# A change to a kernel

A Trainium2 kernel in raw Bass. Each change is traced through the code before it is run; then its result is given, and at the end why.

## The inputs

From the reference program:

~~~python
kernel_name = 'mk_prb_d1_jaxref_r4_488456'
_drawn_inputs = setup_inputs
def setup_inputs(seed: int=0):
    np.random.seed(seed)
    _w = jnp.asarray
    def _L0_attn_setup():
        import jax, jax.numpy as jnp
        import numpy as np
        B, L, D = (4, 1024, 256)
        LN_EPS = 1e-05
        SCAN_EPS = 1e-08
        key = jax.random.key(seed)
        ks = jax.random.split(key, 5)
        s = 1.0 / np.sqrt(D)
        return {'X': jax.random.normal(ks[0], (B, L, D), dtype=jnp.float32), 'Wa': jax.random.normal(ks[1], (D, D), dtype=jnp.float32) * s, 'ba': jnp.zeros((D,), dtype=jnp.float32), 'Wb': jax.random.normal(ks[2], (D, D), dtype=jnp.float32) * s, 'bb': jnp.zeros((D,), dtype=jnp.float32), 'Wc': jax.random.normal(ks[3], (D, D), dtype=jnp.float32) * s, 'bc': jnp.zeros((D,), dtype=jnp.float32), 'gamma': jnp.ones((D,), dtype=jnp.float32), 'beta': jnp.zeros((D,), dtype=jnp.float32), 'h0': jax.random.normal(ks[4], (1, D), dtype=jnp.float32)}
    _L0_attn_in = _L0_attn_setup()
    def _L0_ffn_setup():
        import jax, jax.numpy as jnp
        import numpy as np
        EMB = 256
        FF = 4 * EMB
        def _ternary(w):
            scale = jnp.maximum(jnp.mean(jnp.abs(w)), 1e-08)
            w_t = jnp.clip(jnp.round(w / scale), -1.0, 1.0)
            return w + jax.lax.stop_gradient(w_t - w)
        key = jax.random.key(seed)
        kx, k1, k2, kb1, kb2 = jax.random.split(key, 5)
        x = jax.random.normal(kx, (4, 512, EMB), dtype=jnp.float32)
        lim1 = 1.0 / np.sqrt(EMB)
        lim2 = 1.0 / np.sqrt(FF)
        W1 = jax.random.uniform(k1, (FF, EMB), jnp.float32, -lim1, lim1)
        b1 = jax.random.uniform(kb1, (FF,), jnp.float32, -lim1, lim1)
        W2 = jax.random.uniform(k2, (EMB, FF), jnp.float32, -lim2, lim2)
        b2 = jax.random.uniform(kb2, (EMB,), jnp.float32, -lim2, lim2)
        return {'x': x, 'W1': W1, 'b1': b1, 'W2': W2, 'b2': b2}
    _L0_ffn_in = _L0_ffn_setup()
    _d = {'L0_attn_X': _L0_attn_in['X'], 'L0_attn_Wa': _L0_attn_in['Wa'], 'L0_attn_ba': _L0_attn_in['ba'], 'L0_attn_Wb': _L0_attn_in['Wb'], 'L0_attn_bb': _L0_attn_in['bb'], 'L0_attn_Wc': _L0_attn_in['Wc'], 'L0_attn_bc': _L0_attn_in['bc'], 'L0_attn_gamma': _L0_attn_in['gamma'], 'L0_attn_beta': _L0_attn_in['beta'], 'L0_attn_h0': _L0_attn_in['h0'], 'L0_ffn_W1': _L0_ffn_in['W1'], 'L0_ffn_b1': _L0_ffn_in['b1'], 'L0_ffn_W2': _L0_ffn_in['W2'], 'L0_ffn_b2': _L0_ffn_in['b2']}
    _x0 = _d['L0_attn_X']
    _d['L0_attn_X'] = jax.random.normal(jax.random.fold_in(jax.random.key(seed), 1), (4, 1024, 256), dtype=_x0.dtype)
    del _x0
    return _d
def setup_inputs(seed=0):
    import zlib
    import numpy as np
    out = dict(_drawn_inputs(seed))
    spreads = {'L0_attn_ba': (0.0, 0.8),
     'L0_attn_bb': (0.0, 2.0),
     'L0_attn_bc': (0.0, 2.0),
     'L0_attn_gamma': (1.0, 0.6),
     'L0_attn_beta': (0.0, 0.8)}
    factors = {'L0_attn_Wa': 8.0,
     'L0_attn_Wb': 8.0,
     'L0_attn_Wc': 8.0,
     'L0_attn_h0': 39.373,
     'L0_ffn_b1': 24.272,
     'L0_ffn_b2': 64.0}
    for name, (base, spread) in spreads.items():
        noise = np.random.default_rng([zlib.crc32(name.encode()), seed]).standard_normal(out[name].shape)
        drawn = base * np.exp(spread * noise) if base else spread * noise
        out[name] = jnp.asarray(drawn.astype(out[name].dtype))
    for name, factor in factors.items():
        out[name] = (out[name] * factor).astype(out[name].dtype)
    return out
~~~

## The kernel

This version passes the check below. Parts that the changes do not touch are left out, as marked.

~~~python
from contextlib import ExitStack
import concourse.bass as bass
from concourse import mybir
P = 128
ALU = mybir.AluOpType
ACT = mybir.ActivationFunctionType
AXIS = mybir.AxisListType
F32 = mybir.dt.float32
F16 = mybir.dt.float16
LN_EPS = 1e-5
SCAN_EPS = 1e-8
TERNARY_EPS = 1e-8
ROW_SCALE = 2.0**10
WEIGHT_SCALE = 2.0**6
PROJ_SCALE = ROW_SCALE * WEIGHT_SCALE
LOG_FLOOR = 2.0**-63
ROUNDER = 1.5 * 2.0**23
G_BUFFERS = 5
PIECES = 4
def build(nc, X, Wa, ba, Wb, bb, Wc, bc, gamma, beta, h0, W1, b1, W2, b2, out):
    TILES, L, D = X.shape
    FF = W1.shape[0]
    SUBS = L // P
    KB = D // P
    FB = FF // P
    HALF = L // 2
    HSUBS = SUBS // 2
    NPROJ = 3 * KB
# ... lines 29 to 35 stand in the diff
    with ExitStack() as ctx:
        def sb(name, shape, dt=F32):
            return ctx.enter_context(nc.sbuf_tensor(name, shape, dt))
        def sem(name):
            return ctx.enter_context(nc.semaphore(name))
        slot = [ctx.enter_context(nc.psum_tensor(f"slot{i}", [P, L], F32)) for i in range(4)]
        rows = sb("rows", [P, TILES * SUBS * D])
        xn = sb("xn", [P, SUBS, D])
        zn = sb("zn", [P, SUBS, D])
# ... lines 45 to 48 left out
        x_hi = sb("x_hi", [P, SUBS, KB, P], F16)
        x_lo = sb("x_lo", [P, SUBS, KB, P], F16)
        z_hi = [sb(f"z_hi{i}", [P, SUBS, KB, P], F16) for i in range(2)]
        z_lo = [sb(f"z_lo{i}", [P, SUBS, KB, P], F16) for i in range(2)]
        gate = [sb(f"gate{i}", [P, KB, L]) for i in range(2)]
        keep = sb("keep", [P, KB, L])
        state = sb("state", [P, KB, L])
# ... lines 56 to 73 left out
        par = sb("par", [P, NPAR])
        par_scaled = sb("par_scaled", [P, NPROJ + KB])
# ... lines 76 to 82 stand in the diff
        table_probe = sb("table_probe", [P, 1])
        w_hi = sb("w_hi", [P, KB, NPROJ * P], F16)
        w_lo = sb("w_lo", [P, KB, NPROJ * P], F16)
        w1T = sb("w1T", [P, FB, KB, P], F16)
        w2T = sb("w2T", [P, FB, D], F16)
        def flat(t, a, b):
            return t[:, a:b, :].rearrange("p a b -> p (a b)")
        w_proj = flat(gelu, 0, 2)[:, 0:NPROJ * D].rearrange("p (j d) -> p j d", d=D)
        w1_rows = flat(g_hi, 0, 4).bitcast(F32)
        w1_tern = flat(g_lo, 0, 2)
# ... lines 93 to 99 stand in the diff
        par_loaded = sem("par_loaded")
        proj_loaded = [sem(f"proj_loaded{i}") for i in range(3)]
        w1_loaded = sem("w1_loaded")
        w2_loaded = [sem(f"w2_loaded{k}") for k in range(KB)]
        out_stored = sem("out_stored")
        pool_consts = sem("pool_consts")
# ... lines 106 to 108 left out
        gamma_ready = sem("gamma_ready")
        par_turned = sem("par_turned")
        par_ready = sem("par_ready")
        proj_turned = sem("proj_turned")
# ... lines 113 to 119 stand in the diff
        mean_abs = sem("mean_abs")
        mean_floored = sem("mean_floored")
        scale_ready = sem("scale_ready")
        w1_rounded = sem("w1_rounded")
        w1_ternary = sem("w1_ternary")
        w1_turned = sem("w1_turned")
        w2_rounded = sem("w2_rounded")
        w2_ternary = sem("w2_ternary")
        w2_turned = sem("w2_turned")
        bn_done = sem("bn_done")
        halves_done = sem("halves_done")
# ... lines 131 to 133 left out
        zero_placed = sem("zero_placed")
        xn_done = sem("xn_done")
        zn_done = sem("zn_done")
        residual_done = sem("residual_done")
        z_turned = sem("z_turned")
        z_hi_first = sem("z_hi_first")
        z_lo_first = sem("z_lo_first")
        x_turned = sem("x_turned")
        x_hi_first = sem("x_hi_first")
        x_lo_first = sem("x_lo_first")
# ... lines 144 to 146 left out
        x_lo_made = sem("x_lo_made")
        z_hi_turned = sem("z_hi_turned")
# ... lines 149 to 154 stand in the diff
        log_done = sem("log_done")
# ... lines 156 to 161 stand in the diff
        mixed_done = sem("mixed_done")
        up_summed = sem("up_summed")
# ... lines 164 to 169 left out
        def tile_rows(t, first, n):
            at = (t * SUBS + first) * D
            return rows[:, at:at + n * D]
        def last_block(t, s):
# ... lines 174 to 183 stand in the diff
        def _(sp):
            n = SUBS // PIECES
            for i in range(PIECES):
# ... lines 187 to 198 stand in the diff
                sp.dma_start(tile_rows(t, 0, SUBS).rearrange("p (s d) -> p s d", d=D),
                             x_rows[:, t]).then_inc(x_loaded[t], 16)
            def turn_z(t):
                for src, dst, made, turned in ((z_hi_rows, z_hi[t % 2], z_hi_made, z_hi_turned),
                                               (z_lo_rows, z_lo[t % 2], z_lo_made, z_lo_turned)):
                    sp.wait_ge(made, t)
                    if t >= 2:
                        sp.wait_ge(read_summed, KB * (t - 1))
                    sp.dma_start_transpose(dst[:].rearrange("p s k q -> p (s k) q"), src[:]).then_inc(turned, 16)
            def turn_x_part(t, src, dst, made, turned):
                sp.wait_ge(up_summed, FB * t)
                sp.wait_ge(made, t)
                sp.dma_start_transpose(dst[:].rearrange("p s k q -> p (s k) q"), src[:]).then_inc(turned, 16)
            def turn_x_hi(t):
                turn_x_part(t, x_hi_rows, x_hi, x_hi_made, x_hi_turned)
            def turn_x_lo(t):
                turn_x_part(t, x_lo_rows, x_lo, x_lo_made, x_lo_turned)
            def store(t, s0, n, done):
# ... lines 217 to 223 stand in the diff
                sp.dma_start_transpose(w1T[:, h * FB // 2:(h + 1) * FB // 2].rearrange("p f k q -> p (f k) q"),
                                       w1_tern[:, h * L:(h + 1) * L]).then_inc(w1_turned, 16)
            load_x(2)
            for k in range(KB):
                sp.wait_ge(w2_ternary, k + 1)
                sp.dma_start_transpose(w2T[:, :, k * P:(k + 1) * P], w2_tern[:, k * FF:(k + 1) * FF]
                                       ).then_inc(w2_turned, 16)
# ... lines 231 to 245 left out
            sp.wait_ge(out_stored, 16 * (PAIRS * TILES + 1))
        @block.gpsimd
        def _(pool):
            nc.gpsimd.memset(ident[:], 0.0).then_inc(ident_started, 1)
            pool.wait_ge(ident_started, 1)
            nc.gpsimd.affine_select(out=ident[:], in_=ident[:], compare_op=ALU.not_equal, fill=1.0,
                                    base=0, pattern=[[-1, P]], channel_multiplier=1).then_inc(ident_made, 1)
# ... lines 253 to 259 stand in the diff
                                        ALU.pow).then_inc(rsqrts_done, 1)
            def second_norm(t):
                pool.wait_ge(rsqrts_done, t + 2)
                pool.wait_ge(moments_done, 4 * t + 8)
                if t == 1:
                    pool.wait_ge(z_turned, 2)
# ... lines 266 to 289 left out
            def ternary(m, rows_of, tern, rounded, done):
                pool.wait_ge(scale_ready, m + 1)
                for h in range(2):
                    w = rows_of[:, h * L:(h + 1) * L]
                    nc.gpsimd.tensor_scalar(w, w, per_scale[:, m:m + 1], ROUNDER, ALU.mult, ALU.add).then_inc(rounded, 1)
# ... lines 295 to 297 left out
                    nc.gpsimd.tensor_scalar(tern[:, h * L:(h + 1) * L], w, -ROUNDER, 1.0,
                                            ALU.add, ALU.mult).then_inc(done, 1)
            def low_gelu(t, f):
                pool.wait_ge(g_hi_done, FB * t + f + 1)
                if t >= 1 and f == 0:
                    pool.wait_ge(down_summed, PAIRS * t)
                if t == 0 and f == 6:
                    pool.wait_ge(w2_turned, 16 * KB)
                nc.gpsimd.tensor_tensor(g_lo[:, f, :], gelu[:, f % G_BUFFERS, :], g_hi[:, f, :],
                                        ALU.subtract).then_inc(g_lo_done, 1)
            pool.wait_ge(pool_consts, 1)
            norm_rsqrts(0, slice(0, HSUBS), 4)
            norm_rsqrts(0, slice(HSUBS, SUBS), 8)
            pool.wait_ge(zn_done, SUBS)
# ... lines 312 to 316 left out
            for t in range(TILES):
# ... lines 318 to 321 left out
                if t + 2 < TILES:
                    norm_rsqrts(t + 2, slice(0, SUBS), 4 * t + 16)
                    second_norm(t + 2)
                if t + 1 < TILES:
                    residuals(t + 1)
        @block.scalar
# ... lines 328 to 345 stand in the diff
                nc.scalar.activation(dst[:, h * HSUBS:(h + 1) * HSUBS].rearrange("p s k q -> p (s k q)"), src[:], ACT.Copy,
                                     scale=ROW_SCALE).then_inc(done, 1)
            def magnitude_sums(i, w, out, loaded):
                act.wait_ge(loaded, 16)
                if i:
# ... lines 351 to 372 stand in the diff
                nc.scalar.activation(keep[:, e, :], keep[:, e, :], ACT.Ln, bias=log_floor[:, 0:1],
                                     scale=1.0 / SCAN_EPS).then_inc(log_done, 1)
            def keeps(t):
# ... lines 376 to 381 stand in the diff
                    act.wait_ge(z_hi_turned, 16 * (t - 1))
                nc.scalar.activation(z_hi_rows[:], zn[:].rearrange("p s d -> p (s d)"), ACT.Copy,
                                     scale=ROW_SCALE).then_inc(z_hi_made, 1)
            def high_x(t):
                act.wait_ge(xn_done, SUBS * t + SUBS)
# ... lines 387 to 389 left out
                nc.scalar.activation(x_hi_rows[:], xn[:].rearrange("p s d -> p (s d)"), ACT.Copy,
                                     scale=ROW_SCALE).then_inc(x_hi_made, 1)
            def g_high(t, f):
                act.wait_ge(gelu_done, FB * t + f + 1)
                if t >= 1 and f == 0:
                    act.wait_ge(down_summed, PAIRS * t)
                nc.scalar.copy(g_hi[:, f, :], gelu[:, f % G_BUFFERS, :]).then_inc(g_hi_done, 1)
# ... lines 397 to 410 stand in the diff
                    n = FB * t + f - G_BUFFERS + 1
                    if n > 0:
# ... lines 413 to 421 stand in the diff
                    if t >= 1 and f == 4:
                        mixed(t, 0)
                g_high(t, FB - 1)
# ... lines 425 to 434 left out
        def _(pe):
            def half_subs(half):
                return slice(half * HSUBS, (half + 1) * HSUBS)
            def turn_weights(dst, i0, i1):
                n = (i1 - i0) * KB
                for i in range(i0, i1):
# ... lines 441 to 447 stand in the diff
                for s in range(HSUBS):
                    for k in range(KB):
                        mm = nc.tensor.transpose(dst[:, (s * KB + k) * P:(s * KB + k + 1) * P],
                                                 src[:, h * HSUBS + s, k * P:(k + 1) * P], ident[:])
                mm.then_inc(turned, 1)
            def average_magnitude(i0, i1, dst):
                pe.wait_ge(abs_summed, i1)
# ... lines 455 to 467 stand in the diff
                for n, (w, z, k) in enumerate(passes):
                    for half in range(2):
                        c = slice(half * HALF, (half + 1) * HALF)
                        mm = nc.tensor.matmul(dst[:, c], w[:, k, j * P:(j + 1) * P], z[:, half_subs(half), k, :],
# ... lines 472 to 487 stand in the diff
                    nc.tensor.matmul(slot[3][:, 0:D], still[:, 0:P], still, start=True, stop=True)
# ... lines 489 to 553 stand in the diff
                    mm = nc.tensor.matmul(block_sums(t, s)[:, e * P:(e + 1) * P], state[:, e, s * P:(s + 1) * P], ident[:],
                                          start=False, stop=(e == KB - 1), is_transpose=True, skip_group_check=True)
                return mm
# ... lines 557 to 560 left out
            def project_in(t, e):
                if e == 0:
                    pe.wait_ge(decay_done, KB * t + KB)
                else:
                    pe.wait_ge(state_done, KB * t + 1)
                project(t, in_slot, KB + e).then_inc(in_summed, 1)
            def project_read(t, e):
                if e == 0:
                    pe.wait_ge(gate_done, KB * t + 2)
                else:
                    pe.wait_ge(read_done, KB * t + 1)
                project(t, read_slot, 2 * KB + e).then_inc(read_summed, 1)
            def project_gates(t):
                pe.wait_ge(z_hi_turned, 16 * t)
# ... lines 575 to 581 stand in the diff
                    if t >= 1 and f == 1:
# ... lines 583 to 589 stand in the diff
                if 1 <= t < TILES - 1:
# ... lines 591 to 593 left out
                for h in range(2):
                    pe.wait_ge(gelu_done, FB * t + FB - 1 + h)
                    if last_block(t, (h + 1) * HSUBS - 1):
                        pe.wait_ge(state_done, KB * TILES)
                    for f in range(FB):
                        pe.wait_ge(g_hi_done, FB * t + f + 1)
# ... lines 600 to 613 left out
        def _(dve):
# ... lines 615 to 623 left out
            def moments(t, g, done, c=ALL):
# ... lines 625 to 640 left out
                nc.vector.tensor_scalar(with_eps[:, t, 1, c], var[:, t, c], 1.0 + LN_EPS, LN_EPS * LN_EPS,
                                        ALU.mult, ALU.add).then_inc(moments_done, 1)
            def norm(dst, which, t, s, done):
                nc.vector.tensor_scalar(dst[:, s, :], tile_rows(t, s, 1), minus_mean[:, t, s:s + 1],
                                        rsqrts[:, t, which, s:s + 1], ALU.add, ALU.mult).then_inc(done, 1)
            def first_norm(t):
                dve.wait_ge(rsqrts_done, t + 2)
                if t == 1:
                    dve.wait_ge(x_turned, 2)
                else:
                    dve.wait_ge(x_hi_made, t - 1)
                    dve.wait_ge(x_lo_made, t - 1)
# ... lines 653 to 662 stand in the diff
                dve.wait_ge(hi_done, h + 1)
                c = slice(h * HSUBS, (h + 1) * HSUBS)
                nc.vector.scalar_tensor_tensor(lo[:, c].rearrange("p s k q -> p (s k q)"), src[:], ROW_SCALE,
                                               hi[:, c].rearrange("p s k q -> p (s k q)"),
                                               ALU.mult, ALU.subtract).then_inc(done, 1)
            def low_rows(lo, hi, of, made, made_count, turned, turned_count, done):
# ... lines 669 to 671 left out
                nc.vector.scalar_tensor_tensor(lo[:], of[:].rearrange("p s d -> p (s d)"), ROW_SCALE, hi[:],
                                               ALU.mult, ALU.subtract).then_inc(done, 1)
            def low_z(t):
                low_rows(z_lo_rows, z_hi_rows, zn, z_hi_made, t, z_lo_turned, 16 * (t - 1), z_lo_made)
# ... lines 676 to 698 stand in the diff
                dve.wait_ge(mean_floored, m + 1)
# ... lines 700 to 727 stand in the diff
                dve.wait_ge(read_summed, n)
                nc.vector.scalar_tensor_tensor(state[:, e, :], read_slot[:],
                                               bias_scaled[:, 2 * KB + e:2 * KB + e + 1], state[:, e, :],
                                               ALU.add, ALU.mult).then_inc(read_done, 1)
# ... lines 732 to 743 left out
            nc.vector.tensor_scalar(gamma_scaled[:], slot[0][:, HALF:HALF + KB], WEIGHT_SCALE, None,
                                    ALU.mult).then_inc(gamma_ready, 1)
# ... lines 746 to 748 left out
            for h in range(2):
                dve.wait_ge(rsqrts_done, h + 1)
                for s in range(h * HSUBS, (h + 1) * HSUBS):
                    norm(zn, 1, 0, s, zn_done)
# ... lines 753 to 780 stand in the diff
                else:
# ... lines 782 to 828 left out
~~~

## The check

Each version is built for the chip and then run in the instruction-level simulator with its race detector on. The run must end, and the outputs must be finite and agree with the reference within bounds. A version can fail by a data race, a semaphore race, a deadlock, NaN or inf, wrong values, a read of memory that it has not written, or a refusal by the build. The simulator fills memory that was never written with NaN and refuses most reads of bytes that still belong to an earlier tile.

## Change 1, to the kernel above

~~~diff
--- before.py
+++ after.py
@@ -29,7 +29,7 @@
     BN = 6
     PAIRS = SUBS // 2
     assert L == 1024 and KB == 2 and FB == 8 and D == 2 * P and FF == L and TILES >= 3
-    PROJ_BIAS, STATE0, B2, BETA, B1 = 0, NPROJ, NPROJ + KB, NPROJ + 2 * KB, NPROJ + 3 * KB
+    PROJ_BIAS, STATE0, B2, B1 = 0, NPROJ, NPROJ + KB, NPROJ + 2 * KB
     NPAR = B1 + FB
     x_rows = X.rearrange("b (s p) d -> p b s d", p=P)
     out_rows = out.rearrange("b (s p) d -> p b s d", p=P)
@@ -76,7 +76,9 @@
         bias_gate = sb("bias_gate", [P, KB])
         bias_scaled = sb("bias_scaled", [P, NPROJ])
         gamma_scaled = sb("gamma_scaled", [P, KB])
-        ones = sb("ones", [P, 1])
+        state_doubled = sb("state_doubled", [P, KB])
+        beta_rows = sb("beta_rows", [P, D])
+        beta_sums = sb("beta_sums", [P, NPROJ])
         abs_sums = sb("abs_sums", [P, 1 + KB])
         scales = sb("scales", [P, 2])
         per_scale = sb("per_scale", [P, 2])
@@ -93,7 +95,7 @@
         magnitudes = flat(g_lo, 4, 6)
         w2_rows = flat(gate[1], 0, 2)
         w2_tern = flat(g_lo, 6, 8)
-        w_beta = flat(state, 0, 2)[:, 0:NPROJ * D].rearrange("p (k n) -> p k n", k=KB)
+        w_beta = flat(state, 0, 2)[:, 0:NPROJ * D].rearrange("p (j d) -> p j d", d=D)
         piece_loaded = [sem(f"piece_loaded{i}") for i in range(PIECES)]
         x_loaded = [sem(f"x_loaded{i}") for i in range(TILES)]
         gamma_loaded = sem("gamma_loaded")
@@ -113,7 +115,8 @@
         proj_hi = sem("proj_hi")
         proj_lo = sem("proj_lo")
         par_scaled_made = sem("par_scaled_made")
-        beta_weighted = sem("beta_weighted")
+        beta_loaded = sem("beta_loaded")
+        state_doubled_made = sem("state_doubled_made")
         beta_summed = sem("beta_summed")
         bias_ready = sem("bias_ready")
         abs_summed = sem("abs_summed")
@@ -149,6 +152,8 @@
         z_lo_turned = sem("z_lo_turned")
         x_hi_turned = sem("x_hi_turned")
         x_lo_turned = sem("x_lo_turned")
+        first_gate_summed = sem("first_gate_summed")
+        first_gate_done = sem("first_gate_done")
         gate_summed = sem("gate_summed")
         gate_done = sem("gate_done")
         decay_done = sem("decay_done")
@@ -156,6 +161,7 @@
         keep_done = sem("keep_done")
         in_summed = sem("in_summed")
         read_summed = sem("read_summed")
+        share_done = sem("share_done")
         term_done = sem("term_done")
         state_done = sem("state_done")
         read_done = sem("read_done")
@@ -174,10 +180,14 @@
             return t == TILES - 1 and s == SUBS - 1
         def block_sums(t, s):
             return slot[2][:, 0:D] if last_block(t, s) else pair_sums(s // 2)[:, s % 2 * D:(s % 2 + 1) * D]
-        def gate_slot(t, e):
-            return slot[e] if t == 0 else slot[2 + e]
+        def first_gate(h, e):
+            return slot[e][:, 0:HALF] if h == 0 else slot[2][:, e * HALF:(e + 1) * HALF]
+        def zero_column(t):
+            return slot[0 if t == 0 else 2][:, 0:1]
         in_slot, read_slot = slot[2], slot[3]
         x_turn_slot = (slot[3], slot[1])
+        turned_first = [slot[0][:, k * D:(k + 1) * D] for k in range(KB)]
+        turned_rest = [slot[k][:, HALF:L] for k in range(KB)]
         def pair_sums(i):
             return slot[i // 2][:, i % 2 * HALF:(i % 2 + 1) * HALF]
         @block.sync
@@ -187,12 +197,11 @@
                 sp.dma_start(tile_rows(0, i * n, n).rearrange("p (s d) -> p s d", d=D),
                              x_rows[:, 0, i * n:(i + 1) * n, :]).then_inc(piece_loaded[i], 16)
             sp.dma_start(w_proj[:, 0:KB, :], Wa.rearrange("(k p) d -> p k d", p=P)).then_inc(proj_loaded[0], 16)
-            sp.wait_ge(piece_loaded[PIECES - 2], 16)
-            sp.dma_start(w1_rows.rearrange("p (f d) -> p f d", d=D),
-                         W1.rearrange("(f p) d -> p f d", p=P)).then_inc(w1_loaded, 16)
             for i, w in ((1, Wb), (2, Wc)):
                 sp.dma_start(w_proj[:, i * KB:(i + 1) * KB, :],
                              w.rearrange("(k p) d -> p k d", p=P)).then_inc(proj_loaded[i], 16)
+            sp.dma_start(w1_rows.rearrange("p (f d) -> p f d", d=D),
+                         W1.rearrange("(f p) d -> p f d", p=P)).then_inc(w1_loaded, 16)
             for k in range(KB):
                 sp.dma_start(w2_rows[:, k * FF:(k + 1) * FF], W2[k * P:(k + 1) * P, :]).then_inc(w2_loaded[k], 16)
             def load_x(t):
@@ -217,7 +226,7 @@
                 sp.wait_ge(out_done, done)
                 sp.dma_start(out_rows[:, t, s0:s0 + n, :],
                              tile_rows(t, s0, n).rearrange("p (s d) -> p s d", d=D)).then_inc(out_stored, 16)
-            sp.wait_ge(proj_loaded[2], 16)
+            sp.wait_ge(w1_loaded, 16)
             load_x(1)
             for h in range(2):
                 sp.wait_ge(w1_ternary, h + 1)
@@ -253,7 +262,6 @@
             nc.gpsimd.memset(minus_half[:], -0.5).then_inc(pool_consts, 1)
             nc.gpsimd.memset(averager[:], 1.0 / (FF * D)).then_inc(pool_consts, 1)
             nc.gpsimd.memset(log_floor[:], LOG_FLOOR).then_inc(pool_consts, 1)
-            nc.gpsimd.memset(ones[:], 1.0).then_inc(pool_consts, 1)
             def norm_rsqrts(t, c, done):
                 pool.wait_ge(moments_done, done)
                 nc.gpsimd.tensor_tensor(rsqrts[:, t, :, c], with_eps[:, t, :, c], minus_half[:, :, c],
@@ -328,18 +336,17 @@
         def _(act):
             act.dma_start(gamma_rows[:], gamma.rearrange("(k p) -> k p", p=P)).then_inc(gamma_loaded, 16)
             for at, v in ((PROJ_BIAS, ba), (PROJ_BIAS + KB, bb), (PROJ_BIAS + 2 * KB, bc),
-                          (STATE0, h0.rearrange("a d -> (a d)")), (B2, b2), (BETA, beta), (B1, b1)):
+                          (STATE0, h0.rearrange("a d -> (a d)")), (B2, b2), (B1, b1)):
                 n = v.shape[0] // P
                 act.dma_start(par_rows[at:at + n, :], v.rearrange("(k p) -> k p", p=P)).then_inc(par_loaded, 16)
+            act.dma_start(beta_rows[:], beta.rearrange("(a d) -> a d", a=1).broadcast_to([P, D])
+                          ).then_inc(beta_loaded, 16)
             act.wait_ge(pool_consts, 3)
             nc.scalar.activation(table_probe[:], log_floor[:], ACT.Sigmoid)
             def high_weights(src, j0, j1, n):
                 act.wait_ge(proj_turned, n)
-                width = (j1 - j0) * P
                 for k in range(KB):
-                    if n == 2 and k == KB - 1:
-                        act.wait_ge(beta_weighted, KB + 1)
-                    nc.scalar.activation(w_hi[:, k, j0 * P:j1 * P], src[:, k * width:(k + 1) * width], ACT.Copy,
+                    nc.scalar.activation(w_hi[:, k, j0 * P:j1 * P], src[k], ACT.Copy,
                                          scale=gamma_scaled[:, k:k + 1]).then_inc(proj_hi, 1)
             def high_first(h, turned, src, dst, done):
                 act.wait_ge(turned, h + 1)
@@ -351,22 +358,27 @@
                     act.wait_ge(abs_summed, 1)
                 nc.scalar.activation(out, w, ACT.Abs, accum_out=abs_sums[:, i:i + 1]).then_inc(abs_summed, 1)
             act.wait_ge(gamma_ready, 1)
-            high_weights(slot[0], 0, KB, 1)
+            high_weights(turned_first, 0, KB, 1)
             high_first(0, z_turned, slot[2], z_hi[0], z_hi_first)
             magnitude_sums(0, w1_rows, magnitudes, w1_loaded)
             high_first(1, z_turned, slot[3], z_hi[0], z_hi_first)
-            for k in range(KB):
-                half = slice(k * FF, (k + 1) * FF)
-                magnitude_sums(1 + k, w2_rows[:, half], magnitudes[:, half], w2_loaded[k])
-            high_weights(slot[2], KB, NPROJ, 2)
+            high_weights(turned_rest, KB, NPROJ, 2)
+            def first_gates():
+                act.wait_ge(bias_ready, 1)
+                for h in range(2):
+                    for e in range(KB):
+                        act.wait_ge(first_gate_summed, KB * h + e + 1)
+                        mm = nc.scalar.activation(gate[0][:, e, h * HALF:(h + 1) * HALF], first_gate(h, e), ACT.Sigmoid,
+                                                  bias=bias_gate[:, e:e + 1], scale=1.0 / PROJ_SCALE)
+                        mm.then_inc(gate_done if h == 1 else first_gate_done, 1)
             def gates(t):
                 for e in range(KB):
-                    act.wait_ge(gate_summed, KB * t + e + 1)
+                    act.wait_ge(gate_summed, KB * (t - 1) + e + 1)
                     if t == 1:
                         act.wait_ge(w2_ternary, 2)
                     if t >= 2:
                         act.wait_ge(state_done, KB * (t - 2) + e + 1)
-                    nc.scalar.activation(gate[t % 2][:, e, :], gate_slot(t, e)[:], ACT.Sigmoid, bias=bias_gate[:, e:e + 1],
+                    nc.scalar.activation(gate[t % 2][:, e, :], slot[2 + e][:], ACT.Sigmoid, bias=bias_gate[:, e:e + 1],
                                          scale=1.0 / PROJ_SCALE).then_inc(gate_done, 1)
             def log(t, e):
                 act.wait_ge(decay_done, KB * t + e + 1)
@@ -376,6 +388,9 @@
                 for e in range(KB):
                     act.wait_ge(log_done, KB * t + e + 1)
                     nc.scalar.activation(keep[:, e, :], keep[:, e, :], ACT.Sigmoid).then_inc(keep_done, 1)
+            def balance(e):
+                act.wait_ge(log_done, e + 1)
+                nc.scalar.activation(keep[:, e, :], keep[:, e, :], ACT.Tanh, scale=0.5).then_inc(keep_done, 1)
             def high_z(t):
                 act.wait_ge(zn_done, SUBS * t + SUBS)
                 if t >= 2:
@@ -397,14 +412,15 @@
             def mixed(t, e):
                 act.wait_ge(read_done, KB * t + e + 1)
                 nc.scalar.activation(state[:, e, :], state[:, e, :], ACT.Identity, bias=par[:, B2 + e:B2 + e + 1],
-                                     scale=1.0 / (PROJ_SCALE * PROJ_SCALE)).then_inc(mixed_done, 1)
-            act.wait_ge(bias_ready, 1)
-            gates(0)
+                                     scale=(0.5 if t == 0 else 1.0) / (PROJ_SCALE * PROJ_SCALE)).then_inc(mixed_done, 1)
+            first_gates()
             high_first(0, x_turned, x_turn_slot[0], x_hi, x_hi_first)
-            log(0, 0)
+            for k in range(KB):
+                half = slice(k * FF, (k + 1) * FF)
+                magnitude_sums(1 + k, w2_rows[:, half], magnitudes[:, half], w2_loaded[k])
             high_first(1, x_turned, x_turn_slot[1], x_hi, x_hi_first)
-            log(0, 1)
-            keeps(0)
+            for e in range(KB):
+                log(0, e)
             for t in range(TILES):
                 for f in range(FB):
                     act.wait_ge(up_summed, FB * t + f + 1)
@@ -413,9 +429,15 @@
                         act.wait_ge(g_lo_done, n)
                     nc.scalar.activation(gelu[:, f % G_BUFFERS, :], slot[f % 2][:], ACT.Gelu,
                                          bias=par[:, B1 + f:B1 + f + 1], scale=1.0 / ROW_SCALE).then_inc(gelu_done, 1)
-                    if f >= 1:
+                    if t == 0 and f < KB:
+                        balance(f)
+                    elif t == 0 and f < G_BUFFERS:
+                        g_high(t, f - KB)
+                        if f == G_BUFFERS - 1:
+                            g_high(t, f - 1)
+                    elif f >= 1:
                         g_high(t, f - 1)
-                    if t + 1 < TILES and f == (3 if t == 0 else 1):
+                    if t + 1 < TILES and f == (4 if t == 0 else 1):
                         high_z(t + 1)
                     if 1 <= t < TILES - 1 and f == 3:
                         high_x(t + 1)
@@ -441,7 +463,7 @@
                     pe.wait_ge(proj_loaded[i], 16)
                 for k in range(KB):
                     for j in range(n):
-                        mm = nc.tensor.transpose(dst[:, (k * n + j) * P:(k * n + j + 1) * P],
+                        mm = nc.tensor.transpose(dst[k][:, j * P:(j + 1) * P],
                                                  w_proj[:, i0 * KB + j, k * P:(k + 1) * P], ident[:])
                 mm.then_inc(proj_turned, 1)
             def turn_half(h, src, dst, turned):
@@ -455,13 +477,6 @@
                 for i in range(i0, i1):
                     mm = nc.tensor.matmul(dst, averager[:], abs_sums[:, i:i + 1], start=(i == i0), stop=(i == i1 - 1))
                 mm.then_inc(mean_abs, 1)
-            def sum_beta(dst, j0, j1):
-                pe.wait_ge(beta_weighted, KB if j0 == 0 else 2 * KB)
-                for j in range(j0, j1):
-                    for k in range(KB):
-                        mm = nc.tensor.matmul(dst[:, j - j0:j - j0 + 1], w_beta[:, k, j * P:(j + 1) * P], ones[:],
-                                              start=(k == 0), stop=(k == KB - 1))
-                mm.then_inc(beta_summed, 1)
             def project(t, dst, j):
                 hi, lo = z_hi[t % 2], z_lo[t % 2]
                 passes = [(w, z, k) for w, z in ((w_hi, hi), (w_lo, hi), (w_hi, lo)) for k in range(KB)]
@@ -472,16 +487,18 @@
                                               start=(n == 0), stop=(n == len(passes) - 1))
                 return mm
             def project_gates_half(h):
-                for e in range(KB):
-                    c = slice(h * HALF, (h + 1) * HALF)
-                    for n, (w, z) in enumerate(((w_hi, z_hi[0]), (w_lo, z_hi[0]), (w_hi, z_lo[0]))):
-                        if n == 2:
-                            pe.wait_ge(z_lo_first, h + 1)
+                for e, low_z in ((0, False), (1, False), (0, True), (1, True)):
+                    if low_z:
+                        pe.wait_ge(z_lo_first, h + 1)
+                    elif h == 1 and e == 1:
+                        pe.wait_ge(mean_floored, 1)
+                    for n, (w, z) in enumerate(((w_hi, z_lo[0]),) if low_z else ((w_hi, z_hi[0]), (w_lo, z_hi[0]))):
                         for k in range(KB):
-                            mm = nc.tensor.matmul(slot[e][:, c], w[:, k, e * P:(e + 1) * P], z[:, half_subs(h), k, :],
-                                                  start=(n == 0 and k == 0), stop=(n == 2 and k == KB - 1))
-                    if h == 1:
-                        mm.then_inc(gate_summed, 1)
+                            mm = nc.tensor.matmul(first_gate(h, e), w[:, k, e * P:(e + 1) * P], z[:, half_subs(h), k, :],
+                                                  start=(not low_z and n == 0 and k == 0), stop=(low_z and k == KB - 1),
+                                                  skip_group_check=True)
+                    if low_z:
+                        mm.then_inc(first_gate_summed, 1)
             def keep_warm(n):
                 still = averager[:].bitcast(F16)
                 for _ in range(n):
@@ -489,65 +506,67 @@
             pe.wait_ge(ident_made, 1)
             pe.wait_ge(gamma_loaded, 16)
             nc.tensor.transpose(slot[0][:, HALF:HALF + KB], gamma_rows[:], ident[0:KB, 0:KB]).then_inc(gamma_turned, 1)
-            pe.wait_ge(pool_consts, 4)
+            pe.wait_ge(pool_consts, 2)
             keep_warm(16)
-            turn_weights(slot[0], 0, 1)
+            turn_weights(turned_first, 0, 1)
             keep_warm(8)
-            pe.wait_ge(par_loaded, 16 * 7)
+            pe.wait_ge(par_loaded, 16 * 6)
             nc.tensor.transpose(slot[1][:, 0:NPAR], par_rows[:], ident[0:NPAR, 0:NPAR]).then_inc(par_turned, 1)
             pe.wait_ge(rsqrts_done, 1)
-            keep_warm(12)
-            for h in range(2):
-                pe.wait_ge(zn_done, HSUBS * (h + 1))
-                turn_half(h, zn, slot[2 + h], z_turned)
-                if h == 0:
-                    sum_beta(slot[1][:, HALF + KB:HALF + 2 * KB], 0, KB)
+            keep_warm(8)
+            pe.wait_ge(zn_done, HSUBS)
+            turn_half(0, zn, slot[2], z_turned)
+            pe.wait_ge(gamma_ready, 1)
+            turn_weights(turned_rest, 1, 3)
+            pe.wait_ge(zn_done, SUBS)
+            turn_half(1, zn, slot[3], z_turned)
             pe.wait_ge(proj_lo, KB)
             pe.wait_ge(par_ready, 1)
             pe.wait_ge(z_hi_first, 1)
             project_gates_half(0)
-            pe.wait_ge(bias_ready, 1)
-            average_magnitude(0, 1, slot[1][:, HALF:HALF + 1])
-            turn_weights(slot[2], 1, 3)
+            average_magnitude(0, 1, slot[2][:, HALF:HALF + 1])
             pe.wait_ge(z_hi_first, 2)
-            pe.wait_ge(mean_floored, 1)
             project_gates_half(1)
             pe.wait_ge(xn_done, HSUBS)
-            pe.wait_ge(z_lo_first, 2)
             turn_half(0, xn, x_turn_slot[0], x_turned)
-            pe.wait_ge(gate_done, 1)
+            pe.wait_ge(xn_done, SUBS)
+            pe.wait_ge(first_gate_done, KB)
+            pe.wait_ge(proj_lo, 2 * KB)
+            turn_half(1, xn, x_turn_slot[1], x_turned)
+            pe.wait_ge(gate_done, KB)
+            project(0, in_slot, KB).then_inc(in_summed, 1)
             average_magnitude(1, 1 + KB, slot[0][:, HALF:HALF + 1])
-            pe.wait_ge(proj_lo, 2 * KB)
-            pe.wait_ge(beta_weighted, 2 * KB)
-            project(0, in_slot, KB).then_inc(in_summed, 1)
-            pe.wait_ge(gate_done, 2)
-            pe.wait_ge(xn_done, SUBS)
-            turn_half(1, xn, x_turn_slot[1], x_turned)
-            pe.wait_ge(mean_floored, 2)
-            sum_beta(slot[0][:, HALF + KB:HALF + NPROJ], KB, NPROJ)
             pe.wait_ge(x_lo_first, 1)
             project(0, read_slot, 2 * KB).then_inc(read_summed, 1)
             def up(t, f):
                 if f < 2:
                     if t == 0:
-                        pe.wait_ge(w1_turned, 32)
-                        pe.wait_ge(x_lo_first, 2)
+                        pe.wait_ge(w1_turned, 16)
+                        pe.wait_ge(x_hi_first, 2)
                         if f == 0:
                             pe.wait_ge(decay_done, KB)
-                            pe.wait_ge(bias_ready, 2)
+                            pe.wait_ge(mean_floored, 2)
+                        else:
+                            pe.wait_ge(x_lo_first, 2)
                     else:
                         pe.wait_ge(x_hi_turned, 16 * t)
                         pe.wait_ge(x_lo_turned, 16 * t)
                         pe.wait_ge(out_done, PAIRS * (t - 1) + 2 * (f + 1))
                 else:
                     pe.wait_ge(gelu_done, FB * t + f - 1)
+                if t == 0 and f == FB // 2:
+                    pe.wait_ge(w1_turned, 32)
                 dst = slot[f % 2]
-                for k in range(KB):
-                    for n, xs in enumerate((x_hi, x_lo)):
-                        for half in range(2):
-                            c = slice(half * HALF, (half + 1) * HALF)
-                            mm = nc.tensor.matmul(dst[:, c], w1T[:, f, k, :], xs[:, half_subs(half), k, :],
-                                                  start=(k == 0 and n == 0), stop=(k == KB - 1 and n == 1))
+                passes = [(k, n) for k in range(KB) for n in range(2)]
+                if t == 0 and f == 0:
+                    passes = [(k, n) for n in range(2) for k in range(KB)]
+                for k, n in passes:
+                    if t == 0 and f == 0 and (k, n) == (0, 1):
+                        pe.wait_ge(x_lo_first, 2)
+                    for half in range(2):
+                        c = slice(half * HALF, (half + 1) * HALF)
+                        mm = nc.tensor.matmul(dst[:, c], w1T[:, f, k, :], (x_hi, x_lo)[n][:, half_subs(half), k, :],
+                                              start=(k == 0 and n == 0), stop=(k == KB - 1 and n == 1))
                 mm.then_inc(up_summed, 1)
             def turn_mixed(t, s):
                 for e in range(KB):
@@ -575,7 +594,7 @@
                 pe.wait_ge(z_lo_turned, 16 * t)
                 for e in range(KB):
                     pe.wait_ge((state_done, read_done)[e], KB * t)
-                    project(t, gate_slot(t, e), e).then_inc(gate_summed, 1)
+                    project(t, slot[2 + e], e).then_inc(gate_summed, 1)
             for t in range(TILES):
                 for f in range(FB):
                     up(t, f)
@@ -583,7 +602,7 @@
                         project_in(t, 0)
                     elif t >= 1 and f == 3:
                         project_read(t, 0)
-                    if f == (4 if t == 0 else 5):
+                    if f == 5:
                         project_in(t, 1)
                     if f == 5:
                         project_read(t, 1)
@@ -653,10 +672,9 @@
                 for s in range(SUBS):
                     norm(xn, 0, t, s, xn_done)
             def low_weights(src, j0, j1, n):
-                width = (j1 - j0) * P
                 for k in range(KB):
-                    dve.wait_ge(proj_hi, n + (KB if width < HALF else k + 1))
-                    nc.vector.scalar_tensor_tensor(w_lo[:, k, j0 * P:j1 * P], src[:, k * width:(k + 1) * width],
+                    dve.wait_ge(proj_hi, n + (KB if n == 0 else k + 1))
+                    nc.vector.scalar_tensor_tensor(w_lo[:, k, j0 * P:j1 * P], src[k],
                                                    gamma_scaled[:, k:k + 1], w_hi[:, k, j0 * P:j1 * P],
                                                    ALU.mult, ALU.subtract).then_inc(proj_lo, 1)
             def low_first(h, hi, lo, src, hi_done, done):
@@ -676,23 +694,21 @@
             def low_x(t):
                 dve.wait_ge(xn_done, SUBS * t + SUBS)
                 low_rows(x_lo_rows, x_hi_rows, xn, x_hi_made, t, x_lo_turned, 16 * (t - 1), x_lo_made)
-            def weigh_beta(src, j0, j1):
-                width = (j1 - j0) * P
-                if j0 == 0:
-                    dve.wait_ge(proj_hi, KB)
-                for k in range(KB) if j0 == 0 else reversed(range(KB)):
-                    if j0 > 0:
-                        dve.wait_ge(*((proj_hi, KB + 1) if k == 0 else (proj_turned, 2)))
-                    nc.vector.tensor_scalar(w_beta[:, k, j0 * P:j1 * P], src[:, k * width:(k + 1) * width],
-                                            par[:, BETA + k:BETA + k + 1], None, ALU.mult).then_inc(beta_weighted, 1)
-            def bias_of_gate(sums):
-                dve.wait_ge(beta_summed, 1)
-                nc.vector.tensor_tensor(bias_gate[:], sums, par[:, PROJ_BIAS:PROJ_BIAS + KB],
+            def sum_beta(j0, j1):
+                for j in range(j0, j1):
+                    if j % KB == 0:
+                        dve.wait_ge(proj_loaded[j // KB], 16)
+                    nc.vector.scalar_tensor_tensor(w_beta[:, j, :], w_proj[:, j, :], 1.0, beta_rows[:], ALU.mult, ALU.mult,
+                                                   accum_out=beta_sums[:, j:j + 1]).then_inc(beta_summed, 1)
+            def bias_of_gate():
+                dve.wait_ge(beta_summed, KB)
+                nc.vector.tensor_tensor(bias_gate[:], beta_sums[:, 0:KB], par[:, PROJ_BIAS:PROJ_BIAS + KB],
                                         ALU.add).then_inc(bias_ready, 1)
-            def biases_scaled(sums):
-                dve.wait_ge(beta_summed, 2)
-                nc.vector.scalar_tensor_tensor(bias_scaled[:, KB:NPROJ], sums, PROJ_SCALE, par_scaled[:, KB:NPROJ],
-                                               ALU.mult, ALU.add).then_inc(bias_ready, 1)
+            def biases_scaled():
+                dve.wait_ge(beta_summed, NPROJ)
+                dve.wait_ge(par_scaled_made, 1)
+                nc.vector.scalar_tensor_tensor(bias_scaled[:, KB:NPROJ], beta_sums[:, KB:NPROJ], PROJ_SCALE,
+                                               par_scaled[:, KB:NPROJ], ALU.mult, ALU.add).then_inc(bias_ready, 1)
             def scale(m, mean):
                 dve.wait_ge(mean_abs, m + 1)
                 nc.vector.tensor_scalar(scales[:, m:m + 1], mean, TERNARY_EPS, None, ALU.max).then_inc(mean_floored, 1)
@@ -700,28 +716,37 @@
                 nc.vector.reciprocal(per_scale[:, m:m + 1], scales[:, m:m + 1]).then_inc(scale_ready, 1)
             def place_zero(t):
                 dve.wait_ge(gate_done, KB * t + 1)
-                nc.vector.memset(gate_slot(t, 0)[:, 0:1], 0.0).then_inc(zero_placed, 1)
+                nc.vector.memset(zero_column(t), 0.0).then_inc(zero_placed, 1)
                 dve.wait_ge(zero_placed, t + 1)
             def decay(t, e):
                 dve.wait_ge(gate_done, KB * t + e + 1)
                 if t >= 1:
                     dve.wait_ge(term_done, KB * (t - 1) + e + 1)
                 nc.vector.tensor_tensor_scan(keep[:, e, :], gate[t % 2][:, e, :],
-                                             gate_slot(t, 0)[:, 0:1].broadcast_to([P, L]), 1.0,
+                                             zero_column(t).broadcast_to([P, L]), 1.0,
                                              ALU.mult, ALU.add).then_inc(decay_done, 1)
             def term(t, e):
                 n = KB * t + e + 1
                 dve.wait_ge(in_summed, n)
                 dve.wait_ge(keep_done, n)
-                nc.vector.scalar_tensor_tensor(in_slot[:], in_slot[:], bias_scaled[:, KB + e:KB + e + 1],
-                                               keep[:, e, :], ALU.add, ALU.mult).then_inc(term_done, 1)
+                bias = bias_scaled[:, KB + e:KB + e + 1]
+                if t == 0:
+                    nc.vector.scalar_tensor_tensor(keep[:, e, :], in_slot[:], bias, keep[:, e, :],
+                                                   ALU.add, ALU.mult).then_inc(share_done, 1)
+                    dve.wait_ge(share_done, e + 1)
+                    nc.vector.scalar_tensor_tensor(in_slot[:], in_slot[:], bias, keep[:, e, :],
+                                                   ALU.add, ALU.add).then_inc(term_done, 1)
+                else:
+                    nc.vector.scalar_tensor_tensor(in_slot[:], in_slot[:], bias, keep[:, e, :],
+                                                   ALU.add, ALU.mult).then_inc(term_done, 1)
             def advance(t, e):
                 n = KB * t + e + 1
                 dve.wait_ge(term_done, n)
                 if t >= 1:
                     dve.wait_ge(down_summed, PAIRS * t)
-                nc.vector.tensor_tensor_scan(state[:, e, :], gate[t % 2][:, e, :], in_slot[:],
-                                             par_scaled[:, STATE0 + e:STATE0 + e + 1], ALU.mult, ALU.add).then_inc(state_done, 1)
+                state0 = state_doubled[:, e:e + 1] if t == 0 else par_scaled[:, STATE0 + e:STATE0 + e + 1]
+                nc.vector.tensor_tensor_scan(state[:, e, :], gate[t % 2][:, e, :], in_slot[:], state0,
+                                             ALU.mult, ALU.add).then_inc(state_done, 1)
             def read(t, e):
                 n = KB * t + e + 1
                 dve.wait_ge(state_done, n)
@@ -753,28 +778,31 @@
                 if h == 0:
                     dve.wait_ge(par_turned, 1)
                     nc.vector.tensor_copy(par[:], slot[1][:, 0:NPAR]).then_inc(par_ready, 1)
-                    dve.wait_ge(par_ready, 1)
-                    weigh_beta(slot[0], 0, KB)
-            low_weights(slot[0], 0, KB, 0)
-            bias_of_gate(slot[1][:, HALF + KB:HALF + 2 * KB])
+                    dve.wait_ge(beta_loaded, 16)
+                    sum_beta(0, KB)
+            low_weights(turned_first, 0, KB, 0)
             low_first(0, z_hi[0], z_lo[0], slot[2], z_hi_first, z_lo_first)
+            dve.wait_ge(par_ready, 1)
+            bias_of_gate()
+            sum_beta(KB, NPROJ)
+            scale(0, slot[2][:, HALF:HALF + 1])
+            low_first(1, z_hi[0], z_lo[0], slot[3], z_hi_first, z_lo_first)
+            low_weights(turned_rest, KB, NPROJ, KB)
+            place_zero(0)
+            decay(0, 0)
+            low_first(0, x_hi, x_lo, x_turn_slot[0], x_hi_first, x_lo_first)
+            scale(1, slot[0][:, HALF:HALF + 1])
+            decay(0, 1)
+            low_first(1, x_hi, x_lo, x_turn_slot[1], x_hi_first, x_lo_first)
             nc.vector.tensor_scalar(par_scaled[:], par[:, PROJ_BIAS:STATE0 + KB], PROJ_SCALE, None,
                                     ALU.mult).then_inc(par_scaled_made, 1)
-            low_first(1, z_hi[0], z_lo[0], slot[3], z_hi_first, z_lo_first)
-            scale(0, slot[1][:, HALF:HALF + 1])
-            weigh_beta(slot[2], KB, NPROJ)
-            low_weights(slot[2], KB, NPROJ, KB)
-            place_zero(0)
-            decay(0, 0)
-            scale(1, slot[0][:, HALF:HALF + 1])
-            decay(0, 1)
-            low_first(0, x_hi, x_lo, x_turn_slot[0], x_hi_first, x_lo_first)
-            low_first(1, x_hi, x_lo, x_turn_slot[1], x_hi_first, x_lo_first)
-            dve.wait_ge(par_scaled_made, 1)
-            biases_scaled(slot[0][:, HALF + KB:HALF + NPROJ])
+            nc.vector.tensor_scalar(state_doubled[:], par[:, STATE0:STATE0 + KB], 2.0 * PROJ_SCALE, None,
+                                    ALU.mult).then_inc(state_doubled_made, 1)
+            biases_scaled()
             statistics(1)
             moments(1, 2, 2 * SUBS)
             dve.wait_ge(bias_ready, 2)
+            dve.wait_ge(state_doubled_made, 1)
             for t in range(TILES):
                 if t >= 1:
                     finish(t - 1, PAIRS - 1)
~~~

### Trace

**Step 1. Hunks in order.**
- Constants: BETA goes, so B1 = 10 and NPAR = 18.
- Buffers: `ones` goes. `state_doubled`, `beta_rows` (1 KiB per partition) and `beta_sums` arrive. `w_beta` becomes (j d) over `state`.
- Semaphores: `beta_loaded`, `state_doubled_made`, `first_gate_summed`, `first_gate_done` and `share_done` arrive. `beta_weighted` goes.
- PSUM views: `first_gate`, `zero_column`, `turned_first`, `turned_rest`.
- SP: the W1 load moves after Wb and Wc. `load_x(1)` now waits `w1_loaded`.
- Pool: one memset fewer.
- ACT: beta broadcast DMA, split first gates, w2 magnitudes later, tanh `balance`, halved `mixed` scale, shifted `g_high`.
- PE: new order, `sum_beta` removed, gate passes split, `up` waits `w1_turned` 16 and then 32.
- DVE: beta sums by accumulator, two-step term, doubled initial state, new order.

**Step 2. Parameters and constants.** Six vectors remain (ba, bb, bc, h0, b2, b1), matching `par_loaded, 16 * 6`. Pool's memsets give averager count 2 and log_floor count 3, so PE's wait of 2 and ACT's wait of 3 cover their reads. `beta_rows` is written by the ACT DMA and read after `dve.wait_ge(beta_loaded, 16)`.

**Step 3. Beta sums.** `w_proj[:, j, :]` holds output feature j·128+p with d along the row. Multiplying by `beta_rows` and summing over d gives the same dot product that the removed matmul gave. Could gelu overwrite `w_proj` too early? `gelu[:, 0, :]` needs `up_summed` 1, PE first waits `decay_done, KB`, and both decays follow `sum_beta(KB, NPROJ)` on strict-FIFO DVE. `bias_of_gate` waits 2 sums and `biases_scaled` waits 6. `w_beta` is overwritten by `advance` only after that wait.

**Step 4. PSUM, weights.** Slot i owns banks 2i and 2i+1. `turned_first` is bank 0. `turned_rest` is banks 1 and 3, 4·128 = 512 columns each. Gamma in bank 1 is released by `pe.wait_ge(gamma_ready, 1)`. Parameters sit in bank 2. In `low_weights`, n = 0 waits `proj_hi` 2 because both halves share bank 0. For n = 2 it waits 3 and then 4, with the halves in different banks, so ACT and DVE do not meet in one bank.

**Step 5. First gates.** Half 0 uses banks 0 and 2, after `proj_lo` 2 and `par_ready` 1. Half 1 uses banks 4 and 5, after z half 0 was drained; `z_lo_first` 1 was waited in half 0's low passes. The mean is in bank 5, and `pe.wait_ge(mean_floored, 1)` precedes h = 1, e = 1. Each bank holds one group, with `start` on its first matmul only. `first_gate_summed` runs 1, 2, 3, 4, as ACT expects, and ACT then gives `first_gate_done` 2 and `gate_done` 2.

**Step 6. Following PSUM reuse.** x half 0 takes slot 3 after `z_lo_first` 2. x half 1 takes slot 1 after `first_gate_done` 2 and `proj_lo` 4. The `in_slot` projection waits `gate_done` 2. The second mean goes to bank 1, whose weights were drained at `proj_lo` 4, while the decay reads bank 0. `up(0, 0)` waits both `decay_done` 2 and `mean_floored` 2. `up(0, 1)` waits `x_lo_first` 2 before slot 1 is overwritten.

**Step 7. Deadlock?** PE's second mean needs `abs_summed` 3. ACT reaches it after x half 0, which PE turned earlier. DVE's `scale(0, ...)` needs `mean_abs` 1, and PE gives it after half 0's low passes, which need only `z_lo_first` 1, earlier on DVE. `project_in(0, 1)` at f = 5 needs `state_done` 1, which comes from `balance(0)` after gelu 0. No cycle appears.

**Step 8. Tanh arithmetic.** tanh(x/2) = 2·sigmoid(x) − 1. The first DVE pass forms (in+b)·tanh, and the second adds in+b, giving 2·sigmoid·(in+b). `state_doubled` matches, and `mixed` at t = 0 multiplies by 0.5. `share_done` orders the two passes. A vanished decay gives tanh near −1 and a finite term near 0.

**Step 9. Weaker W1 waits.** `up(0, 0)` used to wait `w1_turned, 32`. Now it runs `pe.wait_ge(w1_turned, 16)`, with 32 only at f = 4. Who increments it? SP runs, for h = 0 and 1, `sp.wait_ge(w1_ternary, h + 1)` and then a transpose with `.then_inc(w1_turned, 16)`. Between the two there is no wait on `w1_turned`. `w1_ternary` 2 comes from Pool, whose printed second-half lines do not require the first DMA to finish, though lines 295 to 297 are left out. So both DMAs may be in flight on one semaphore.

The Trainium skill's DMA page ("Why a DMA increments its semaphore by 16 and not by 1") says that the participating engines finish independently, and that two in-flight DMAs sharing a semaphore let a threshold be filled partly by the later one. Example: 12 increments from h = 0 plus 4 from h = 1 meet 16, with part of `w1T[:, 0:4]` not landed. PE then reads `w1T[:, 0, k, :]`. The old total of 32 was unambiguous; 16 is not. SP queue order does not cure this, since the same page denies completion order.

**Step 10. Can something else order h = 0 before h = 1's increments?** PE's other waits at f = 0 are `x_hi_first` 2, `decay_done` 2 and `mean_floored` 2. None depends on a W1 transpose. The suspicion stands.

**Step 11. Scratch aliases of the second half.** `w1_tern` is `g_lo[0:2]`, so h = 1 reads `g_lo[1]`. ACT's f = 3 trip needs only up 3, under the 16 wait, and performs `g_high(0, 1)`, giving `g_hi_done` 2. Pool's `low_gelu(0, 1)` then writes `g_lo[:, 1, :]`. Its printed waits contain no `w1_turned`, so nothing printed orders it after the h = 1 DMA read. This is a second fault, a data race. `g_hi[2]`, which aliases W1's second half, is written at f = 4 after the 32 wait and is covered. Pool's lines 318 to 321 are left out.

**Step 12. Weighing.** The PSUM moves, beta sums and tanh form hold. Two faults share one cause. The ambiguous `w1_turned` 16 is met first, at `up(0, 0)`. The overwrite of `g_lo[1]` comes several gelu steps later and could be reported instead, if the detector treats transposes on one queue as ordered. The forecast is failure by a semaphore race at PE's wait for `w1_turned` 16, with the data race as runner-up.

Verdict before the run: it fails with a semaphore race (chance of passing: 14 in 100).

### Result

The version failed with a semaphore race.

~~~text
SemaphoreRace: SP (I-67) increments semaphore 138:w1_turned from 16 to 32 and is not ordered after PE (I-806)'s wait for it >= 16, which can be met by SP (I-65) (incremented it to 16) and also by this update: on hardware the wait may pass after either.
~~~

## Trying a fix

Step 9 found it: SP I-65 and I-67 are the two W1 transposes raising `w1_turned` to 16 and 32, and PE I-806 is the first-half wait. SP must wait for 16 before issuing the second. Step 11's overwrite of `g_lo[1]` needs Pool to wait for 32.

~~~diff
--- before.py
+++ after.py
@@ -231,4 +231,6 @@
             for h in range(2):
                 sp.wait_ge(w1_ternary, h + 1)
+                if h == 1:
+                    sp.wait_ge(w1_turned, 16)
                 sp.dma_start_transpose(w1T[:, h * FB // 2:(h + 1) * FB // 2].rearrange("p f k q -> p (f k) q"),
                                        w1_tern[:, h * L:(h + 1) * L]).then_inc(w1_turned, 16)
@@ -310,4 +312,6 @@
                 if t >= 1 and f == 0:
                     pool.wait_ge(down_summed, PAIRS * t)
+                if t == 0 and f == 1:
+                    pool.wait_ge(w1_turned, 32)
                 if t == 0 and f == 6:
                     pool.wait_ge(w2_turned, 16 * KB)
~~~

The second increment becomes ordered after the increments that PE's wait for 16 counts, so that wait can only mean the first half. Pool writes `g_lo[:, 1, :]` only after both transposes have read it. The counts stay 16 and 32, and neither wait depends on a gelu, so no cycle appears. The remaining risk is a later fault in the reordered PSUM use or numbers outside the bounds after the tanh form, which the first message could have hidden. Chance of passing: 83 in 100.

The patched version passed the check.

The pass confirms that the semaphore race is gone. It does not prove the Pool wait, which no run tested alone, and the patched version was not run on a chip. The patch cures the fault and keeps PE's early start, but gives up any overlap of the two W1 transposes. The forecast's "only after both transposes have read it" is false: only the second transpose reads `g_lo[:, 1, :]`. `w2_turned` needs no such mend at its printed Pool wait, which takes the full total.

## Why change 1 failed

An increment that a wait did not count is safe if it is ordered after that wait, or after the increments that the wait counted. The message reports that the first order is missing, and the Trainium skill's DMA page describes the hazard: a threshold can be reached partly by the later DMA's increments. Before the change PE waited for the full total, which no partial mix of increments can reach.

A chip is exposed too: PE could read part of `w1T[:, 0:4]` before it lands. Wrong numbers on a chip were not run.

The trace in hindsight. The first forecast, failure by a semaphore race at PE's lowered wait, was right and for the right cause. Step 9 decided it, and step 10 excluded PE's other waits. Step 10's list is incomplete: `up(0, 0)` also waits `x_lo_first` 2 before its first low matmul. That wait comes after matmuls that already read `w1T`, so the finding stands.

Step 11's "needs only up 3" is true of the call `up(0, 3)`, but false if read as a semaphore count: ACT waits `up_summed` at `FB * t + f + 1` = 4 there. `up(0, 3)` lies under the 16 wait, so the finding stands. Step 11's data race on `g_lo[1]` was not reported by any run. It is likely from the printed waits but not proven, since the Pool wait was not tested alone and lines 318 to 321 are left out. The result settles step 9's doubt over lines 295 to 297: nothing in them kept the second transpose's increment behind the first's.

To carry over. When a wait for the full total of two DMAs on one semaphore is lowered to the first one's share, check that the second DMA's increment is ordered after that wait or after the first DMA's completion. Also check that whoever overwrites the second DMA's source, previously covered by the full wait, still has a wait.
